# A change to a kernel

A Trainium2 kernel in raw Bass. Each change is traced through the code before it is run; then its result is given, and at the end why.

## The inputs

From the reference program:

~~~python
kernel_name = 'mk_cond_seq_d1_seqx_r2_edeae8'
_drawn_inputs = setup_inputs
def setup_inputs(seed: int=0):
    np.random.seed(seed)
    _w = jnp.asarray
    def _rec_inputs():
        import jax
        import jax.numpy as jnp
        _rk = jax.random.key(seed)
        x = -0.000125 + 0.9999 * jax.random.normal(jax.random.fold_in(_rk, 1), (16, 512, 512), jnp.float32)
        _lenS = 512 - jax.random.randint(jax.random.fold_in(_rk, 7), (16,), 0, max(1, 512 // 4) + 1, jnp.int32)
        _lenS2 = 512 - jax.random.randint(jax.random.fold_in(_rk, 8), (16,), 0, max(1, 512 // 4) + 1, jnp.int32)
        cond_256 = 0.0061147 + 1.02565 * jax.random.normal(jax.random.fold_in(_rk, 11), (16, 128), jnp.float32)
        return (x, cond_256)
    x, cond_256 = _rec_inputs()
    def _L0_cond_setup():
        import jax, jax.numpy as jnp
        import numpy as np
        DIM = 512
        BN = 128
        H = 128
        DELTA_SCALE = 0.1
        key = jax.random.key(seed)
        ks = jax.random.split(key, 10)
        B, L = (16, 1024)
        def init(k, shape, fan_in):
            bound = 1.0 / np.sqrt(fan_in)
            return jax.random.uniform(k, shape, jnp.float32, -bound, bound)
        return {'x': jax.random.normal(ks[0], (B, L, DIM), jnp.float32), 'h_lang': jax.random.normal(ks[1], (B, H), jnp.float32), 'Wd': init(ks[2], (BN, DIM), DIM), 'bd': init(ks[3], (BN,), DIM), 'Wu': init(ks[4], (DIM, BN), BN), 'bu': init(ks[5], (DIM,), BN), 'Wdd': init(ks[6], (BN * DIM, H), H), 'bdd': init(ks[7], (BN * DIM,), H), 'Wdu': init(ks[8], (DIM * BN, H), H), 'bdu': init(ks[9], (DIM * BN,), H)}
    _L0_cond_all = _L0_cond_setup()
    _L0_cond_in = {k: v for k, v in _L0_cond_all.items() if k in ('Wd', 'bd', 'Wu', 'bu', 'Wdd', 'bdd', 'Wdu', 'bdu')}
    del _L0_cond_all
    return {'x': x, 'cond_256': cond_256, 'L0_cond_Wd': _L0_cond_in['Wd'], 'L0_cond_bd': _L0_cond_in['bd'], 'L0_cond_Wu': _L0_cond_in['Wu'], 'L0_cond_bu': _L0_cond_in['bu'], 'L0_cond_Wdd': _L0_cond_in['Wdd'], 'L0_cond_bdd': _L0_cond_in['bdd'], 'L0_cond_Wdu': _L0_cond_in['Wdu'], 'L0_cond_bdu': _L0_cond_in['bdu']}
def setup_inputs(seed=0):
    import zlib
    import numpy as np
    out = dict(_drawn_inputs(seed))
    spreads = {}
    factors = {'L0_cond_bd': 4.969}
    for name, (base, spread) in spreads.items():
        noise = np.random.default_rng([zlib.crc32(name.encode()), seed]).standard_normal(out[name].shape)
        drawn = base * np.exp(spread * noise) if base else spread * noise
        out[name] = jnp.asarray(drawn.astype(out[name].dtype))
    for name, factor in factors.items():
        out[name] = (out[name] * factor).astype(out[name].dtype)
    return out
~~~

## The kernel

This version passes the check below.

~~~python
from contextlib import ExitStack
import concourse.bass as bass
from concourse import mybir
BATCH, SEQ, DIM, NECK, COND = 16, 512, 512, 128, 128
P = 128
DCH = DIM // P
CP = 2
GROUP = [6, 6, 4]
FIRST = [0, 6, 12]
GROUPS = len(GROUP)
QUAD = 32
NQ = P // QUAD
BANK = 512
PER = BANK // QUAD
TILE = NQ * BANK
TILES = NECK * DIM // TILE
PAIRS = TILES // 2
CH_TILES = TILES // DCH
CH_PAIRS = PAIRS // DCH
RING = 5
SLOTS = 4
SLOT_OF = [0, 1, 2, 3, 1, 2, 3]
MAIN_BANKS = 6
DELTA_SCALE = 0.1
def build(nc, wdd, wdu, bases, small, x, out):
    f32 = mybir.dt.float32
    ALU = mybir.AluOpType
    ACT = mybir.ActivationFunctionType
    with ExitStack() as ctx:
        def sbuf(name, shape):
            return ctx.enter_context(nc.sbuf_tensor(name, shape, f32))
        def sem(name):
            return ctx.enter_context(nc.semaphore(name))
        x_sb = sbuf("x_sb", [P, BATCH * DCH * SEQ])
        neck = sbuf("neck", [P, BATCH, DCH * NECK])
        wu = sbuf("wu", [P, 2, BATCH, P])
        ring = sbuf("ring", [P, RING, TILE])
        turned = sbuf("turned", [P, 2 * BANK])
        base = sbuf("base", [P, DIM])
        small_sb = sbuf("small_sb", [P, QUAD + 1 + DCH])
        cond_t = small_sb[:, 0:QUAD]
        bd_col = small_sb[:, QUAD:QUAD + 1]
        BU = QUAD + 1
        raw = wu[:, 1].rearrange("p b n -> p (b n)").rearrange("p (k n) -> p k n", k=4)
        gen_ps = ctx.enter_context(nc.psum_tensor("gen_ps", [P, 2 * BANK], f32))
        main_ps = [ctx.enter_context(nc.psum_tensor(f"main_ps{n}", [P, SEQ], f32)) for n in range(MAIN_BANKS)]
        bases_loaded = sem("bases_loaded")
        up_bases_loaded = sem("up_bases_loaded")
        small_loaded = sem("small_loaded")
        wdd_loaded = [sem(f"wdd_loaded{n}") for n in range(SLOTS)]
        wdd_end_loaded = [sem(f"wdd_end_loaded{n}") for n in range(2)]
        wdu_loaded = [sem(f"wdu_loaded{n}") for n in range(RING)]
        x_loaded = [[sem(f"x_loaded{g}_{c}") for c in range(DCH)] for g in range(GROUPS)]
        base_made = sem("base_made")
        generated = sem("generated")
        wdu_used = sem("wdu_used")
        gen_turned = sem("gen_turned")
        weights_ready = sem("weights_ready")
        down_done = sem("down_done")
        relu_done = sem("relu_done")
        up_done = sem("up_done")
        out_ready = sem("out_ready")
        out_stored = sem("out_stored")
        def x_at(g, c, b, n):
            at = ((FIRST[g] * DCH) + c * GROUP[g] + b) * SEQ
            return x_sb[:, at:at + n * SEQ]
        def x_col(c, b):
            g = 0 if b < FIRST[1] else 1 if b < FIRST[2] else 2
            return x_at(g, c, b - FIRST[g], 1)
        def wdd_slot(k):
            at = SLOT_OF[k] * 4 * TILE
            return x_sb[:, at:at + 4 * TILE]
        def wdd_cols(p, h, j):
            if p >= PAIRS - 2:
                return ring[:, 2 * (p - PAIRS + 2) + h, j * BANK:(j + 1) * BANK]
            at = (SLOT_OF[p // 2] * 4 + p % 2 * 2 + h) * TILE + j * BANK
            return x_sb[:, at:at + BANK]
        def store(eng, c, g, b, n):
            eng.wait_ge(out_ready, c * BATCH + FIRST[g] + b + n)
            at = (c * BATCH + FIRST[g]) * P * SEQ
            here = out[at:at + GROUP[g] * P * SEQ].rearrange("(p b l) -> p b l", p=P, b=GROUP[g])
            eng.dma_start(here[:, b:b + n, :], x_at(g, c, b, n).rearrange("p (b l) -> p b l", b=n))\
                .then_inc(out_stored, 16)
        def loads_and_stores(sp):
            def load_x(g, c, n):
                at = (FIRST[g] * DCH + c * GROUP[g]) * SEQ * P
                size = n * GROUP[g] * SEQ
                sp.dma_start(x_sb[:, at // P:at // P + size],
                             x[at:at + P * size].rearrange("(p n) -> p n", p=P)).then_inc(x_loaded[g][c], 16)
            def load_wdu(t):
                if t >= RING:
                    sp.wait_ge(wdu_used, t - RING + 1)
                sp.dma_start(ring[:, t % RING, :], wdu[t]).then_inc(wdu_loaded[t % RING], 16)
            def load_wdd(k):
                at = k * 4 * TILE * P
                sp.dma_start(wdd_slot(k), wdd[at:at + 4 * TILE * P].rearrange("(p n) -> p n", p=P))\
                    .then_inc(wdd_loaded[SLOT_OF[k]], 16)
            def load_wdd_end(e):
                at = (PAIRS - 2 + e) * 2 * TILE * P
                sp.dma_start(ring[:, 2 * e:2 * e + 2, :], wdd[at:at + 2 * TILE * P]
                             .rearrange("(p t n) -> p t n", p=P, t=2)).then_inc(wdd_end_loaded[e], 16)
            sp.dma_start(raw[:, 0:2, :], bases[0]).then_inc(bases_loaded, 16)
            for k in range(SLOTS):
                load_wdd(k)
            for k in range(SLOTS, 6):
                sp.wait_ge(generated, 2 * (k - 3) + 2)
                load_wdd(k)
            load_x(0, 0, 2)
            sp.wait_ge(generated, 8)
            load_wdd(6)
            sp.wait_ge(generated, 10)
            load_x(0, 2, 1)
            load_wdd_end(0)
            load_wdd_end(1)
            load_x(0, 3, 1)
            sp.wait_ge(generated, 12)
            load_x(1, 0, 2)
            sp.wait_ge(generated, PAIRS - 1)
            load_wdu(0)
            load_wdu(1)
            load_x(1, 2, 2)
            sp.wait_ge(generated, PAIRS)
            load_wdu(2)
            load_wdu(3)
            load_x(2, 0, 2)
            load_wdu(4)
            load_wdu(5)
            load_x(2, 2, 2)
            for t in range(6, TILES):
                load_wdu(t)
            store(sp, 1, 1, 0, 6)
            store(sp, 1, 2, 0, 4)
            store(sp, 2, 0, 0, 6)
        def products(pe):
            def gen_free(p):
                if p > 0:
                    pe.wait_ge(gen_turned, p)
            def gen_wdd(p):
                gen_free(p)
                if p >= PAIRS - 2:
                    pe.wait_ge(wdd_end_loaded[p - PAIRS + 2], 16)
                else:
                    pe.wait_ge(wdd_loaded[SLOT_OF[p // 2]], 16 * (p // 2 // SLOTS + 1))
                for h in range(2):
                    for j in range(NQ):
                        last = nc.tensor.matmul(gen_ps[QUAD * j:QUAD * j + QUAD, h * BANK:h * BANK + BANK],
                                                cond_t, wdd_cols(p, h, j), start=True, stop=True)
                last.then_inc(generated, 1)
            def gen_wdu(m):
                gen_free(PAIRS + m)
                for h in range(2):
                    t = 2 * m + h
                    pe.wait_ge(wdu_loaded[t % RING], 16 * (t // RING + 1))
                    for j in range(NQ):
                        last = nc.tensor.matmul(gen_ps[QUAD * j:QUAD * j + QUAD, h * BANK:h * BANK + BANK],
                                                cond_t, ring[:, t % RING, j * BANK:(j + 1) * BANK], start=True, stop=True)
                    last.then_inc(wdu_used, 1)
            def down(first, end, c, n):
                for b in range(first, end):
                    if c == 0 and b >= MAIN_BANKS:
                        pe.wait_ge(relu_done, b - MAIN_BANKS + 1)
                    for k in range(c, c + n):
                        last = nc.tensor.matmul(main_ps[b % MAIN_BANKS][:, :], neck[:, b, k * NECK:(k + 1) * NECK],
                                                x_col(k, b), start=(k == 0), stop=(k == DCH - 1))
                    if c + n == DCH:
                        last.then_inc(down_done, 1)
            def ups(c, first, end):
                for b in range(first, end):
                    u = c * BATCH + b
                    if u < MAIN_BANKS:
                        pe.wait_ge(relu_done, BATCH - MAIN_BANKS + u + 1)
                    else:
                        pe.wait_ge(out_ready, u - MAIN_BANKS + 1)
                    nc.tensor.matmul(main_ps[(BATCH + u) % MAIN_BANKS][:, :], wu[:, c % 2, b, :],
                                     neck[:, b, :], start=True, stop=True).then_inc(up_done, 1)
            pe.wait_ge(small_loaded, 16)
            for p in range(12):
                gen_wdd(p)
            pe.wait_ge(weights_ready, PAIRS // 2)
            pe.wait_ge(x_loaded[0][0], 16)
            down(0, 6, 0, 2)
            gen_wdd(12)
            gen_wdd(13)
            pe.wait_ge(weights_ready, 3 * PAIRS // 4)
            pe.wait_ge(x_loaded[0][2], 16)
            down(0, 3, 2, 1)
            gen_wdd(14)
            down(3, 6, 2, 1)
            gen_wdd(15)
            pe.wait_ge(weights_ready, PAIRS)
            pe.wait_ge(x_loaded[0][3], 16)
            down(0, 6, 3, 1)
            pe.wait_ge(x_loaded[1][0], 16)
            down(6, 12, 0, 2)
            gen_wdu(0)
            pe.wait_ge(x_loaded[1][2], 16)
            down(6, 12, 2, 2)
            gen_wdu(1)
            pe.wait_ge(x_loaded[2][0], 16)
            down(12, 16, 0, 2)
            gen_wdu(2)
            pe.wait_ge(x_loaded[2][2], 16)
            down(12, 14, 2, 2)
            gen_wdu(3)
            down(14, 16, 2, 2)
            gen_wdu(4)
            pe.wait_ge(weights_ready, PAIRS + CH_PAIRS)
            ups(0, 0, 4)
            gen_wdu(5)
            ups(0, 4, 8)
            gen_wdu(6)
            ups(0, 8, 12)
            gen_wdu(7)
            ups(0, 12, 16)
            gen_wdu(8)
            pe.wait_ge(weights_ready, PAIRS + 2 * CH_PAIRS)
            ups(1, 0, 4)
            gen_wdu(9)
            ups(1, 4, 8)
            gen_wdu(10)
            ups(1, 8, 12)
            gen_wdu(11)
            ups(1, 12, 16)
            gen_wdu(12)
            pe.wait_ge(weights_ready, PAIRS + 3 * CH_PAIRS)
            ups(2, 0, 4)
            gen_wdu(13)
            ups(2, 4, 9)
            gen_wdu(14)
            ups(2, 9, 13)
            gen_wdu(15)
            ups(2, 13, 16)
            pe.wait_ge(weights_ready, PAIRS + 4 * CH_PAIRS)
            ups(3, 0, 16)
        def weights_and_sums(dve):
            def make_base(which):
                nc.vector.scalar_tensor_tensor(out=base[:, :], in0=raw[:, 2 * which + 1, :], scalar=DELTA_SCALE,
                                               in1=raw[:, 2 * which, :], op0=ALU.mult, op1=ALU.add)\
                    .then_inc(base_made, 1)
                dve.wait_ge(base_made, which + 1)
            def weights(p, dst, col):
                if p < PAIRS:
                    dve.wait_ge(generated, p + 1)
                else:
                    dve.wait_ge(wdu_used, 2 * (p - PAIRS) + 2)
                if p > 0:
                    dve.wait_ge(weights_ready, p)
                nc.vector.transpose(turned[:, :], gen_ps[:, :]).then_inc(gen_turned, 1)
                dve.wait_ge(gen_turned, p + 1)
                delta = turned[:, :].rearrange("p (q b) -> p b q", b=QUAD)[:, 0:BATCH, :]
                nc.vector.scalar_tensor_tensor(out=dst, in0=delta, scalar=DELTA_SCALE,
                                               in1=base[:, col:col + 2 * PER].unsqueeze(1)
                                               .to_broadcast([P, BATCH, 2 * PER]),
                                               op0=ALU.mult, op1=ALU.add).then_inc(weights_ready, 1)
            def neck_weights(p):
                weights(p, neck[:, :, 2 * PER * p:2 * PER * p + 2 * PER], 2 * PER * p)
            def up_weights(m):
                col = 2 * PER * (m % CH_PAIRS)
                weights(PAIRS + m, wu[:, (m // CH_PAIRS) % 2, :, col:col + 2 * PER], 2 * PER * m)
            def add_xs(c, first, end):
                for b in range(first, end):
                    u = c * BATCH + b
                    dve.wait_ge(up_done, u + 1)
                    nc.vector.scalar_tensor_tensor(out=x_col(c, b), in0=main_ps[(BATCH + u) % MAIN_BANKS][:, :],
                                                   scalar=small_sb[:, BU + c:BU + c + 1], in1=x_col(c, b),
                                                   op0=ALU.add, op1=ALU.add).then_inc(out_ready, 1)
            dve.wait_ge(bases_loaded, 16)
            make_base(0)
            for p in range(PAIRS):
                neck_weights(p)
            dve.wait_ge(weights_ready, PAIRS)
            dve.wait_ge(up_bases_loaded, 16)
            make_base(1)
            for m in range(5):
                up_weights(m)
            add_xs(0, 0, 4)
            up_weights(5)
            add_xs(0, 4, 8)
            up_weights(6)
            add_xs(0, 8, 12)
            up_weights(7)
            add_xs(0, 12, 16)
            up_weights(8)
            add_xs(1, 0, 4)
            up_weights(9)
            add_xs(1, 4, 8)
            up_weights(10)
            add_xs(1, 8, 12)
            up_weights(11)
            add_xs(1, 12, 16)
            up_weights(12)
            add_xs(2, 0, 4)
            up_weights(13)
            add_xs(2, 4, 9)
            up_weights(14)
            add_xs(2, 9, 13)
            up_weights(15)
            add_xs(2, 13, 16)
            add_xs(3, 0, 16)
        def activations_and_stores(act):
            act.dma_start(small_sb[:, :], small).then_inc(small_loaded, 16)
            act.wait_ge(small_loaded, 16)
            act.wait_ge(generated, PAIRS - 1)
            act.dma_start(raw[:, 2:4, :], bases[1]).then_inc(up_bases_loaded, 16)
            def relu(b):
                act.wait_ge(down_done, b + 1)
                nc.scalar.activation(neck[:, b, :], main_ps[b % MAIN_BANKS][:, :], ACT.Relu, bias=bd_col)\
                    .then_inc(relu_done, 1)
            for b in range(BATCH):
                relu(b)
            store(act, 0, 0, 0, 6)
            store(act, 0, 1, 0, 6)
            store(act, 0, 2, 0, 4)
            store(act, 1, 0, 0, 6)
            store(act, 2, 1, 0, 6)
            store(act, 2, 2, 0, 4)
            store(act, 3, 0, 0, 6)
            store(act, 3, 1, 0, 6)
            store(act, 3, 2, 0, 2)
            store(act, 3, 2, 2, 2)
            act.wait_ge(out_stored, 16 * 13)
        loads_and_stores(nc.sync)
        products(nc.tensor)
        weights_and_sums(nc.vector)
        activations_and_stores(nc.scalar)
def kernel(x, cond_256, L0_cond_Wd, L0_cond_bd, L0_cond_Wu, L0_cond_bu, L0_cond_Wdd, L0_cond_bdd,
           L0_cond_Wdu, L0_cond_bdu):
    import numpy as np
    import concourse.bacc as bacc
    from concourse.bass_utils import run_bass_kernel_spmd
    def lay(a):
        return np.ascontiguousarray(a)
    Wd, bd, Wu, bu, Wdd, bdd, Wdu, bdu = (np.asarray(a) for a in (
        L0_cond_Wd, L0_cond_bd, L0_cond_Wu, L0_cond_bu, L0_cond_Wdd, L0_cond_bdd, L0_cond_Wdu, L0_cond_bdu))
    wdd = Wdd.reshape(CH_TILES, PER, DCH, NQ, QUAD, COND).transpose(2, 0, 5, 3, 1, 4).reshape(TILES, COND, TILE)
    wdu = Wdu.reshape(TILES, PER, NQ, QUAD, COND).transpose(0, 4, 2, 1, 3)
    bases = [a.reshape(NECK, DCH, P).transpose(2, 1, 0).reshape(P, DIM) for a in (Wd, bdd)]
    bases += [a.reshape(DIM, NECK).T for a in (Wu, bdu)]
    pad = np.zeros((COND, QUAD - BATCH), np.float32)
    chunks = np.asarray(x).transpose(0, 2, 1).reshape(BATCH, DCH, P, SEQ)
    pieces = [(FIRST[g], GROUP[g], (2, 1, 0, 3), chunks[:, c:c + n])
              for g, c, n in ((0, 0, 2), (0, 2, 1), (0, 3, 1), (1, 0, 2), (1, 2, 2), (2, 0, 2), (2, 2, 2))]
    arrays = {
        "wdd": np.concatenate([wdd[t:t + n].transpose(1, 0, 2).ravel()
                               for t, n in [(4 * k, 4) for k in range(7)] + [(28, 2), (30, 2)]]),
        "wdu": lay(wdu.reshape(TILES, COND, TILE)),
        "bases": lay(np.stack([np.concatenate(bases[0:2], axis=1), np.concatenate(bases[2:4], axis=1)]).reshape(2, P, 2, DIM)),
        "small": lay(np.concatenate([np.asarray(cond_256).T, pad, bd[:, None], bu.reshape(DCH, P).T], axis=1)),
        "x": np.concatenate([xt[f:f + n].transpose(*order).ravel() for f, n, order, xt in pieces]),
    }
    nc = bacc.Bacc("TRN2", target_bir_lowering=False, num_devices=1, dynamic_dma_scratch_size=1024)
    args = [nc.dram_tensor(n, a.shape, mybir.dt.from_np(a.dtype), kind="ExternalInput").ap()
            for n, a in arrays.items()]
    out = nc.dram_tensor("out", (BATCH * DIM * SEQ,), mybir.dt.float32, kind="ExternalOutput").ap()
    build(nc, *args, out)
    got = run_bass_kernel_spmd(nc, [arrays], core_ids=[0]).results[0]["out"]
    got = got.reshape(DCH, BATCH * P * SEQ)
    got = [got[:, FIRST[g] * P * SEQ:(FIRST[g] + GROUP[g]) * P * SEQ].reshape(DCH, P, GROUP[g], SEQ)
           .transpose(2, 3, 0, 1).reshape(GROUP[g], SEQ, DIM) for g in range(GROUPS)]
    return lay(np.concatenate(got))
~~~

## The check

Each version is built for the chip and then run in the instruction-level simulator with its race detector on. The run must end, and the outputs must be finite and agree with the reference within bounds. A version can fail by a data race, a semaphore race, a deadlock, NaN or inf, wrong values, a read of memory that it has not written, or a refusal by the build. The simulator fills memory that was never written with NaN and refuses most reads of bytes that still belong to an earlier tile. The race detector takes semaphore waits and drains, with what follows from them, as order. Queue order serves between TensorE's matmuls and transposes, except in the row-tile case below; on another engine it does not order a compute instruction's write after an earlier compute instruction's read, whatever the distance. It also counts as data races, when nothing orders them, two engines on one PSUM bank and 32-partition quadrant, reads included; two matmuls from different row tiles of one tiling mode into one bank and quadrant; and two Pool instructions in which different Q7 cores both read or both write the same 16 partitions, the cores being counted from each operand's start partition. A wait on an engine's compute instruction covers its earlier compute instructions. Most reads of SBUF or PSUM bytes last written under another tensor's name are refused, padding included.

## Change 1, to the kernel above

~~~diff
--- before.py
+++ after.py
@@ -17,7 +17,8 @@
 PAIRS = TILES // 2
 CH_TILES = TILES // DCH
 CH_PAIRS = PAIRS // DCH
-RING = 5
+RING = 3
+RUN = BATCH // CH_PAIRS
 SLOTS = 4
 SLOT_OF = [0, 1, 2, 3, 1, 2, 3]
 MAIN_BANKS = 6
@@ -33,16 +34,16 @@
             return ctx.enter_context(nc.semaphore(name))
         x_sb = sbuf("x_sb", [P, BATCH * DCH * SEQ])
         neck = sbuf("neck", [P, BATCH, DCH * NECK])
-        wu = sbuf("wu", [P, 2, BATCH, P])
-        ring = sbuf("ring", [P, RING, TILE])
-        turned = sbuf("turned", [P, 2 * BANK])
+        wu = sbuf("wu", [P, CH_PAIRS, RUN * P])
+        ring = sbuf("ring", [P, RING, 2 * TILE])
+        turned = [sbuf(f"turned{n}", [P, BANK]) for n in range(2)]
         base = sbuf("base", [P, DIM])
-        small_sb = sbuf("small_sb", [P, QUAD + 1 + DCH])
-        cond_t = small_sb[:, 0:QUAD]
-        bd_col = small_sb[:, QUAD:QUAD + 1]
-        BU = QUAD + 1
-        raw = wu[:, 1].rearrange("p b n -> p (b n)").rearrange("p (k n) -> p k n", k=4)
-        gen_ps = ctx.enter_context(nc.psum_tensor("gen_ps", [P, 2 * BANK], f32))
+        small_sb = sbuf("small_sb", [P, 2 * QUAD + 1 + DCH])
+        cond_t = [small_sb[:, h * QUAD:(h + 1) * QUAD] for h in range(2)]
+        BU = 2 * QUAD + 1
+        bd_col = small_sb[:, BU - 1:BU]
+        raw = wu[:, :, :].rearrange("p i n -> p (i n)").rearrange("p (k n) -> p k n", k=4)
+        gen_ps = [ctx.enter_context(nc.psum_tensor(f"gen_ps{n}", [P, BANK], f32)) for n in range(2)]
         main_ps = [ctx.enter_context(nc.psum_tensor(f"main_ps{n}", [P, SEQ], f32)) for n in range(MAIN_BANKS)]
         bases_loaded = sem("bases_loaded")
         up_bases_loaded = sem("up_bases_loaded")
@@ -53,7 +54,6 @@
         x_loaded = [[sem(f"x_loaded{g}_{c}") for c in range(DCH)] for g in range(GROUPS)]
         base_made = sem("base_made")
         generated = sem("generated")
-        wdu_used = sem("wdu_used")
         gen_turned = sem("gen_turned")
         weights_ready = sem("weights_ready")
         down_done = sem("down_done")
@@ -61,6 +61,10 @@
         up_done = sem("up_done")
         out_ready = sem("out_ready")
         out_stored = sem("out_stored")
+        def wu_of(c, b):
+            if c % 2 == 0:
+                return wu[:, b // RUN, :].rearrange("p (d b) -> p b d", b=RUN)[:, b % RUN, :]
+            return wu[:, :, :].rearrange("p j (k b) -> p b (j k)", b=BATCH)[:, b, :]
         def x_at(g, c, b, n):
             at = ((FIRST[g] * DCH) + c * GROUP[g] + b) * SEQ
             return x_sb[:, at:at + n * SEQ]
@@ -72,7 +76,8 @@
             return x_sb[:, at:at + 4 * TILE]
         def wdd_cols(p, h, j):
             if p >= PAIRS - 2:
-                return ring[:, 2 * (p - PAIRS + 2) + h, j * BANK:(j + 1) * BANK]
+                at = h * TILE + j * BANK
+                return ring[:, p - PAIRS + 2, at:at + BANK]
             at = (SLOT_OF[p // 2] * 4 + p % 2 * 2 + h) * TILE + j * BANK
             return x_sb[:, at:at + BANK]
         def store(eng, c, g, b, n):
@@ -87,18 +92,18 @@
                 size = n * GROUP[g] * SEQ
                 sp.dma_start(x_sb[:, at // P:at // P + size],
                              x[at:at + P * size].rearrange("(p n) -> p n", p=P)).then_inc(x_loaded[g][c], 16)
-            def load_wdu(t):
-                if t >= RING:
-                    sp.wait_ge(wdu_used, t - RING + 1)
-                sp.dma_start(ring[:, t % RING, :], wdu[t]).then_inc(wdu_loaded[t % RING], 16)
+            def load_wdu(m):
+                if m >= RING:
+                    sp.wait_ge(generated, PAIRS + m - RING + 1)
+                sp.dma_start(ring[:, m % RING, :], wdu[m]).then_inc(wdu_loaded[m % RING], 16)
             def load_wdd(k):
                 at = k * 4 * TILE * P
                 sp.dma_start(wdd_slot(k), wdd[at:at + 4 * TILE * P].rearrange("(p n) -> p n", p=P))\
                     .then_inc(wdd_loaded[SLOT_OF[k]], 16)
             def load_wdd_end(e):
                 at = (PAIRS - 2 + e) * 2 * TILE * P
-                sp.dma_start(ring[:, 2 * e:2 * e + 2, :], wdd[at:at + 2 * TILE * P]
-                             .rearrange("(p t n) -> p t n", p=P, t=2)).then_inc(wdd_end_loaded[e], 16)
+                sp.dma_start(ring[:, e, :], wdd[at:at + 2 * TILE * P].rearrange("(p n) -> p n", p=P))\
+                    .then_inc(wdd_end_loaded[e], 16)
             sp.dma_start(raw[:, 0:2, :], bases[0]).then_inc(bases_loaded, 16)
             for k in range(SLOTS):
                 load_wdd(k)
@@ -117,24 +122,21 @@
             load_x(1, 0, 2)
             sp.wait_ge(generated, PAIRS - 1)
             load_wdu(0)
-            load_wdu(1)
             load_x(1, 2, 2)
             sp.wait_ge(generated, PAIRS)
+            load_wdu(1)
+            load_x(2, 0, 2)
             load_wdu(2)
-            load_wdu(3)
-            load_x(2, 0, 2)
-            load_wdu(4)
-            load_wdu(5)
             load_x(2, 2, 2)
-            for t in range(6, TILES):
-                load_wdu(t)
+            for m in range(3, PAIRS):
+                load_wdu(m)
             store(sp, 1, 1, 0, 6)
             store(sp, 1, 2, 0, 4)
             store(sp, 2, 0, 0, 6)
         def products(pe):
             def gen_free(p):
-                if p > 0:
-                    pe.wait_ge(gen_turned, p)
+                if p >= 2:
+                    pe.wait_ge(gen_turned, p - 1)
             def gen_wdd(p):
                 gen_free(p)
                 if p >= PAIRS - 2:
@@ -143,18 +145,18 @@
                     pe.wait_ge(wdd_loaded[SLOT_OF[p // 2]], 16 * (p // 2 // SLOTS + 1))
                 for h in range(2):
                     for j in range(NQ):
-                        last = nc.tensor.matmul(gen_ps[QUAD * j:QUAD * j + QUAD, h * BANK:h * BANK + BANK],
-                                                cond_t, wdd_cols(p, h, j), start=True, stop=True)
+                        last = nc.tensor.matmul(gen_ps[p % 2][QUAD * j:QUAD * j + QUAD, :], cond_t[h],
+                                                wdd_cols(p, h, j), start=(h == 0), stop=(h == 1))
                 last.then_inc(generated, 1)
             def gen_wdu(m):
                 gen_free(PAIRS + m)
+                pe.wait_ge(wdu_loaded[m % RING], 16 * (m // RING + 1))
                 for h in range(2):
-                    t = 2 * m + h
-                    pe.wait_ge(wdu_loaded[t % RING], 16 * (t // RING + 1))
                     for j in range(NQ):
-                        last = nc.tensor.matmul(gen_ps[QUAD * j:QUAD * j + QUAD, h * BANK:h * BANK + BANK],
-                                                cond_t, ring[:, t % RING, j * BANK:(j + 1) * BANK], start=True, stop=True)
-                    last.then_inc(wdu_used, 1)
+                        at = h * TILE + j * BANK
+                        last = nc.tensor.matmul(gen_ps[m % 2][QUAD * j:QUAD * j + QUAD, :], cond_t[h],
+                                                ring[:, m % RING, at:at + BANK], start=(h == 0), stop=(h == 1))
+                last.then_inc(generated, 1)
             def down(first, end, c, n):
                 for b in range(first, end):
                     if c == 0 and b >= MAIN_BANKS:
@@ -171,7 +173,7 @@
                         pe.wait_ge(relu_done, BATCH - MAIN_BANKS + u + 1)
                     else:
                         pe.wait_ge(out_ready, u - MAIN_BANKS + 1)
-                    nc.tensor.matmul(main_ps[(BATCH + u) % MAIN_BANKS][:, :], wu[:, c % 2, b, :],
+                    nc.tensor.matmul(main_ps[(BATCH + u) % MAIN_BANKS][:, :], wu_of(c, b),
                                      neck[:, b, :], start=True, stop=True).then_inc(up_done, 1)
             pe.wait_ge(small_loaded, 16)
             for p in range(12):
@@ -204,59 +206,50 @@
             gen_wdu(3)
             down(14, 16, 2, 2)
             gen_wdu(4)
-            pe.wait_ge(weights_ready, PAIRS + CH_PAIRS)
-            ups(0, 0, 4)
-            gen_wdu(5)
-            ups(0, 4, 8)
-            gen_wdu(6)
-            ups(0, 8, 12)
-            gen_wdu(7)
-            ups(0, 12, 16)
-            gen_wdu(8)
-            pe.wait_ge(weights_ready, PAIRS + 2 * CH_PAIRS)
-            ups(1, 0, 4)
-            gen_wdu(9)
-            ups(1, 4, 8)
-            gen_wdu(10)
-            ups(1, 8, 12)
-            gen_wdu(11)
-            ups(1, 12, 16)
-            gen_wdu(12)
-            pe.wait_ge(weights_ready, PAIRS + 3 * CH_PAIRS)
-            ups(2, 0, 4)
-            gen_wdu(13)
-            ups(2, 4, 9)
-            gen_wdu(14)
-            ups(2, 9, 13)
-            gen_wdu(15)
-            ups(2, 13, 16)
-            pe.wait_ge(weights_ready, PAIRS + 4 * CH_PAIRS)
-            ups(3, 0, 16)
+            for c in range(DCH):
+                pe.wait_ge(weights_ready, PAIRS + (c + 1) * CH_PAIRS)
+                for i in range(CH_PAIRS):
+                    ups(c, i * RUN, (i + 1) * RUN)
+                    g = (c + 1) * CH_PAIRS + i + 1
+                    if g < PAIRS:
+                        gen_wdu(g)
         def weights_and_sums(dve):
             def make_base(which):
                 nc.vector.scalar_tensor_tensor(out=base[:, :], in0=raw[:, 2 * which + 1, :], scalar=DELTA_SCALE,
                                                in1=raw[:, 2 * which, :], op0=ALU.mult, op1=ALU.add)\
                     .then_inc(base_made, 1)
                 dve.wait_ge(base_made, which + 1)
-            def weights(p, dst, col):
-                if p < PAIRS:
-                    dve.wait_ge(generated, p + 1)
-                else:
-                    dve.wait_ge(wdu_used, 2 * (p - PAIRS) + 2)
-                if p > 0:
-                    dve.wait_ge(weights_ready, p)
-                nc.vector.transpose(turned[:, :], gen_ps[:, :]).then_inc(gen_turned, 1)
+            def turn(p):
+                dve.wait_ge(generated, p + 1)
+                if p >= 2:
+                    dve.wait_ge(weights_ready, p - 1)
+                nc.vector.transpose(turned[p % 2][:, :], gen_ps[p % 2][:, :]).then_inc(gen_turned, 1)
+            def neck_weights(p):
+                turn(p)
                 dve.wait_ge(gen_turned, p + 1)
-                delta = turned[:, :].rearrange("p (q b) -> p b q", b=QUAD)[:, 0:BATCH, :]
-                nc.vector.scalar_tensor_tensor(out=dst, in0=delta, scalar=DELTA_SCALE,
+                col = 2 * PER * p
+                delta = turned[p % 2][:, :].rearrange("p (k b) -> p b k", b=BATCH)
+                nc.vector.scalar_tensor_tensor(out=neck[:, :, col:col + 2 * PER], in0=delta, scalar=DELTA_SCALE,
                                                in1=base[:, col:col + 2 * PER].unsqueeze(1)
                                                .to_broadcast([P, BATCH, 2 * PER]),
                                                op0=ALU.mult, op1=ALU.add).then_inc(weights_ready, 1)
-            def neck_weights(p):
-                weights(p, neck[:, :, 2 * PER * p:2 * PER * p + 2 * PER], 2 * PER * p)
-            def up_weights(m):
-                col = 2 * PER * (m % CH_PAIRS)
-                weights(PAIRS + m, wu[:, (m // CH_PAIRS) % 2, :, col:col + 2 * PER], 2 * PER * m)
+            def up_place(m):
+                p = PAIRS + m
+                dve.wait_ge(gen_turned, p + 1)
+                if m >= CH_PAIRS:
+                    dve.wait_ge(up_done, (m - CH_PAIRS + 1) * RUN)
+                c, j = divmod(m, CH_PAIRS)
+                mine = base[:, 2 * PER * m:2 * PER * (m + 1)]
+                if c % 2 == 0:
+                    dst = wu[:, :, :].rearrange("p r (k j b) -> p j k r b", j=CH_PAIRS, b=RUN)[:, j]
+                    delta = turned[p % 2][:, :].rearrange("p (k r b) -> p k r b", r=CH_PAIRS, b=RUN)
+                    mine = mine.unsqueeze(2).unsqueeze(3).to_broadcast([P, 2 * PER, CH_PAIRS, RUN])
+                else:
+                    dst = wu[:, j, :].rearrange("p (k b) -> p k b", b=BATCH)
+                    delta = turned[p % 2][:, :].rearrange("p (k b) -> p k b", b=BATCH)
+                    mine = mine.unsqueeze(2).to_broadcast([P, 2 * PER, BATCH])
+                nc.vector.scalar_tensor_tensor(out=dst, in0=delta, scalar=DELTA_SCALE, in1=mine,
+                                               op0=ALU.mult, op1=ALU.add).then_inc(weights_ready, 1)
             def add_xs(c, first, end):
                 for b in range(first, end):
                     u = c * BATCH + b
@@ -271,32 +264,18 @@
             dve.wait_ge(weights_ready, PAIRS)
             dve.wait_ge(up_bases_loaded, 16)
             make_base(1)
-            for m in range(5):
-                up_weights(m)
-            add_xs(0, 0, 4)
-            up_weights(5)
-            add_xs(0, 4, 8)
-            up_weights(6)
-            add_xs(0, 8, 12)
-            up_weights(7)
-            add_xs(0, 12, 16)
-            up_weights(8)
-            add_xs(1, 0, 4)
-            up_weights(9)
-            add_xs(1, 4, 8)
-            up_weights(10)
-            add_xs(1, 8, 12)
-            up_weights(11)
-            add_xs(1, 12, 16)
-            up_weights(12)
-            add_xs(2, 0, 4)
-            up_weights(13)
-            add_xs(2, 4, 9)
-            up_weights(14)
-            add_xs(2, 9, 13)
-            up_weights(15)
-            add_xs(2, 13, 16)
-            add_xs(3, 0, 16)
+            for m in range(CH_PAIRS):
+                turn(PAIRS + m)
+                up_place(m)
+            turn(PAIRS + CH_PAIRS)
+            for c in range(DCH):
+                for i in range(CH_PAIRS):
+                    g = (c + 1) * CH_PAIRS + i
+                    add_xs(c, i * RUN, (i + 1) * RUN)
+                    if g < PAIRS:
+                        up_place(g)
+                    if g + 1 < PAIRS:
+                        turn(PAIRS + g + 1)
         def activations_and_stores(act):
             act.dma_start(small_sb[:, :], small).then_inc(small_loaded, 16)
             act.wait_ge(small_loaded, 16)
@@ -332,10 +311,12 @@
         return np.ascontiguousarray(a)
     Wd, bd, Wu, bu, Wdd, bdd, Wdu, bdu = (np.asarray(a) for a in (
         L0_cond_Wd, L0_cond_bd, L0_cond_Wu, L0_cond_bu, L0_cond_Wdd, L0_cond_bdd, L0_cond_Wdu, L0_cond_bdu))
-    wdd = Wdd.reshape(CH_TILES, PER, DCH, NQ, QUAD, COND).transpose(2, 0, 5, 3, 1, 4).reshape(TILES, COND, TILE)
-    wdu = Wdu.reshape(TILES, PER, NQ, QUAD, COND).transpose(0, 4, 2, 1, 3)
+    wdd = Wdd.reshape(CH_PAIRS, PER, 2, DCH, NQ, QUAD, COND).transpose(3, 0, 2, 6, 4, 1, 5).reshape(TILES, COND, TILE)
+    d_of = np.concatenate([[c * P + (4 * k + j if c % 2 == 0 else 2 * PER * j + k) for k in range(2 * PER)]
+                           for c in range(DCH) for j in range(CH_PAIRS)])
+    wdu = Wdu.reshape(DIM, NECK, COND)[d_of].reshape(PAIRS, PER, 2, NQ, QUAD, COND).transpose(0, 5, 2, 3, 1, 4)
     bases = [a.reshape(NECK, DCH, P).transpose(2, 1, 0).reshape(P, DIM) for a in (Wd, bdd)]
-    bases += [a.reshape(DIM, NECK).T for a in (Wu, bdu)]
+    bases += [a.reshape(DIM, NECK)[d_of].T for a in (Wu, bdu)]
     pad = np.zeros((COND, QUAD - BATCH), np.float32)
     chunks = np.asarray(x).transpose(0, 2, 1).reshape(BATCH, DCH, P, SEQ)
     pieces = [(FIRST[g], GROUP[g], (2, 1, 0, 3), chunks[:, c:c + n])
@@ -343,9 +324,9 @@
     arrays = {
         "wdd": np.concatenate([wdd[t:t + n].transpose(1, 0, 2).ravel()
                                for t, n in [(4 * k, 4) for k in range(7)] + [(28, 2), (30, 2)]]),
-        "wdu": lay(wdu.reshape(TILES, COND, TILE)),
+        "wdu": lay(wdu.reshape(PAIRS, COND, 2 * TILE)),
         "bases": lay(np.stack([np.concatenate(bases[0:2], axis=1), np.concatenate(bases[2:4], axis=1)]).reshape(2, P, 2, DIM)),
-        "small": lay(np.concatenate([np.asarray(cond_256).T, pad, bd[:, None], bu.reshape(DCH, P).T], axis=1)),
+        "small": lay(np.concatenate([np.asarray(cond_256).T, pad, pad, np.asarray(cond_256).T, bd[:, None], bu.reshape(DCH, P).T], axis=1)),
         "x": np.concatenate([xt[f:f + n].transpose(*order).ravel() for f, n, order, xt in pieces]),
     }
     nc = bacc.Bacc("TRN2", target_bir_lowering=False, num_devices=1, dynamic_dma_scratch_size=1024)
~~~

### Trace

1. Hunks in order.
 - Constants: `RING = 3`, `RUN = 4`.
 - Buffers: `wu` becomes one [P,4,512] buffer. `ring` has 3 slots of 4096 columns. `turned` and `gen_ps` become two one-bank halves. `small_sb` has 69 columns, `cond_t` is a list, and `raw` covers all of `wu`.
 - `wdu_used` is removed, and `wu_of` is added.
 - Loads: `wdd_cols`, `load_wdd_end` and `load_wdu` go by pair, gated on `generated`.
 - Products: `gen_free` is two deep. The generator matmuls accumulate over h. The `ups` order becomes a loop.
 - DVE: `turn`, `neck_weights`, `up_place` and a new schedule.
 - Host: new `wdd`, `wdu`, `d_of`, bases and small layouts.

2. Space, in bytes per partition: x 131072 + neck 32768 + wu 8192 + ring 49152 + turned 4096 + base 2048 + small 276 = 227604. Active 229376 less the 1024 scratch is 228352, so a few hundred bytes remain. PSUM: two `gen_ps` plus six `main_ps`, one bank each, is 8. Both fit.

3. Accumulation in a generator bank. For h=0 the stationary operand is cond then 16 zero columns; for h=1 it is 16 zero columns then cond. Host `small` is cond, pad, pad, cond, bd, bu: 16+16+16+16+1+4 = 69, with `bd_col` at 64 and `BU` at 65, which match. Each quadrant gets `start=(h == 0)` then `stop=(h == 1)`. Does the start on quadrant j=1 clear quadrant 0? The Trainium skill's PSUM page limits the clear to the bank × the quadrants written, so no. The second matmul adds zeros on rows 0-15 and the h=1 product on rows 16-31. The four matmuls of one h differ by column tile, with K=128 throughout, so no row tiles differ.

4. Layout after the 32×32 transpose. Row 32j+16h+b, column 32·blk+q becomes partition 32j+q, column 32·blk+16h+b = 16k+b with k = 2·blk+h. Host `wdd`: n = 32·cp+2·per+h, transposed to (DCH, CH_PAIRS, h, COND, NQ, PER, QUAD), which gives tile 2p+h and column j·512+per·32+q. `neck_weights` reads "(k b) -> b k" into columns 32p to 32p+31, where `base` has c·128+n. Values agree. `wdu` reshapes to (16,16,2,4,32,128) and transposes to (pair, COND, h, NQ, PER, QUAD), matching `at = h * TILE + j * BANK`.

5. Up weights, even c. `dst` addresses r·512+16k+4j+b, and `wu_of` reads batch 4r+b at d·4+b in row r. So d = 4k+j, and `d_of` says `4 * k + j`. `delta` index 16k+4r+b is 16k+batch. Odd c: `dst` is j·512+16k+b, and `wu_of` merges (j k) with strides 512 and 16 over 32 values of k (32·16 = 512, so it merges), giving d = 32j+k. `d_of` says `2 * PER * j + k`. Bases are permuted by the same `d_of`, and `mine` takes columns 32m to 32m+31. Output channels are therefore in natural order, so `bu` stays valid.

6. Is each new operand legal? The even `dst` is a partition dim plus three free dims (32, 4, 4 with steps 16, 512, 1); `mine` has steps 1, 0, 0. The skill's DVE state page speaks of three 3-D patterns for the two-tensor form, and its SBUF page of a 4-D layout; three free dims fit that as read. All later dims remain inside one partition. SBUF inputs start at partition 0. The strided stationary operands have one free dim of 128, with step 4 or 16.

7. Generator hand-off. PE: `pe.wait_ge(gen_turned, p - 1)` before p. For p=2 it needs `turn(0)`, the last reader of `gen_ps[0]`; for p=31 it needs 30, that is `turn(29)`. PAIRS is even, so `gen_ps[m % 2]` is the same half as p%2. DVE: `generated` ≥ p+1, incremented after the h=1, j=3 matmul; matmuls complete in order. While DVE reads one bank PE writes the other, so banks stay apart. `turned[p % 2]`: `dve.wait_ge(weights_ready, p - 1)` covers the reader for pair p-2, and each reader waits `gen_turned` ≥ p+1.

8. Ring. `wdd_end` uses slots 0 and 1 for pairs 14 and 15. `load_wdu(0)` follows `generated` ≥ 15, `load_wdu(1)` follows ≥ 16, and slot 2 was unused. m=3 waits 17 (gen_wdu(0)); m=15 waits 29 (gen_wdu(12), p=28). PE waits 16·(m//3+1): 16, 32 at m=3, 96 at m=15. Could two increments of one slot be in flight together? No: load m follows the matmuls that waited for load m-3. The x loads keep their earlier `generated` gates, and `generated` still counts 1 per wdd pair.

9. `raw` over `wu`. The second bases DMA writes columns 1024-2047 of the flat `wu`; does `up_place(0)` overwrite it before use? `make_base(1)` waits `up_bases_loaded`, then its own `base_made` 2, before any `up_place`. `base` itself is rewritten after `weights_ready` 16. Closed.

10. Single `wu` reused while PE reads it, which is the sharp place. m=4 writes row 0 under `up_done` ≥ 4; row 0 holds chunk 0's batches 0-3, done at 4. m=7: row 3, 16. m=8 writes offsets 0-3 of every group of 16 in all rows, which are chunk 1's batches 0-3; its wait is (8-4+1)·4 = 20 = 16+4. m=11: 32. m=12 writes row 0, chunk 2's batches 0-3, wait 36. m=15: 48. Each write hits just the freed batches. Earlier DVE writes to those bytes are ordered through PE's `weights_ready` wait (20, 24, 28, 32) and `up_done`.

11. Can the new orders lock? PE issues gen_wdu(0..4), needing at most `gen_turned` 19, and DVE turns 16-19 during its first loop, then 20. PE waits 20, runs ups(0,0,4), gen_wdu(5) (needs 20 turned), ups(0,4,8) with `out_ready` up to 2, from add_xs(0,0,4). DVE then places 4 and turns 21, needing gen_wdu(5), already issued. PE at ups(0,8,12) needs `out_ready` 6, behind turn(21) only. Chunk 1 needs 24, that is `up_place(7)`, needing turn(23), gen_wdu(7) (issued at i=2) and `up_done` 16. Last: gen_wdu(15) at c=2, i=2; turn(31) after `up_place(14)`; `up_place(15)` at `up_done` 48, then chunk 3's wait 32. No cycle.

12. Removed `wdu_used` has no remaining user: the DVE and SP waits now use `generated`. Main bank reuse still waits on `relu_done` or `out_ready`, and 13 stores still match `16 * 13`.

13. Forecast: nothing found fails. The riskiest access is `up_place` writing the one `wu` buffer under live matmul reads, closed by `dve.wait_ge(up_done, (m - CH_PAIRS + 1) * RUN)` with the alternating layouts. Residual doubt is a builder refusal of the three-free-dim operands.

Verdict before the run: it passes the check (chance of passing: 88 in 100).

### Result

The version was refused by the build.

~~~text
AssertionError: scalar_tensor_tensor: in1 lowers to [[512, 128], [1, 32], [0, 4], [0, 4]], which has 3 free dimensions of more than one element; the compiler back end takes at most two besides the partition dimension (contiguous dimensions merge: slice or rearrange the operand so that they do, or issue one scalar_tensor_tensor per outer index) (the compiler back end: "ScalarTensorTensor instruction requires 2D or 3D inputs")
  line 336, in kernel: build(nc, *args, out)
  line 303, in build: weights_and_sums(nc.vector)
  line 269, in weights_and_sums: up_place(m)
  line 251, in up_place: nc.vector.scalar_tensor_tensor(out=dst, in0=delta, scalar=DELTA_SCALE, in1=mine,
~~~

## Why change 1 failed

Another version passed the same check. Against the failing version (the hunks that bear on the fault; 3 others are left out):

~~~diff
--- before.py
+++ after.py
@@ -19,6 +19,7 @@
 CH_PAIRS = PAIRS // DCH
 RING = 3
 RUN = BATCH // CH_PAIRS
+DEALT = [i * RUN + r for r in range(RUN) for i in range(BATCH // RUN)]
 SLOTS = 4
 SLOT_OF = [0, 1, 2, 3, 1, 2, 3]
 MAIN_BANKS = 6
@@ -63,8 +65,8 @@
         out_stored = sem("out_stored")
         def wu_of(c, b):
             if c % 2 == 0:
-                return wu[:, b // RUN, :].rearrange("p (d b) -> p b d", b=RUN)[:, b % RUN, :]
-            return wu[:, :, :].rearrange("p j (k b) -> p b (j k)", b=BATCH)[:, b, :]
+                return wu[:, b // RUN, b % RUN * P:(b % RUN + 1) * P]
+            return wu[:, :, :].rearrange("p j (k b) -> p b (j k)", b=BATCH)[:, DEALT.index(b), :]
         def x_at(g, c, b, n):
             at = ((FIRST[g] * DCH) + c * GROUP[g] + b) * SEQ
             return x_sb[:, at:at + n * SEQ]
@@ -151,10 +153,11 @@
             def gen_wdu(m):
                 gen_free(PAIRS + m)
                 pe.wait_ge(wdu_loaded[m % RING], 16 * (m // RING + 1))
+                cond = cond_t if m // CH_PAIRS % 2 == 0 else cond_dealt
                 for h in range(2):
                     for j in range(NQ):
                         at = h * TILE + j * BANK
-                        last = nc.tensor.matmul(gen_ps[m % 2][QUAD * j:QUAD * j + QUAD, :], cond_t[h],
+                        last = nc.tensor.matmul(gen_ps[m % 2][QUAD * j:QUAD * j + QUAD, :], cond[h],
                                                 ring[:, m % RING, at:at + BANK], start=(h == 0), stop=(h == 1))
                 last.then_inc(generated, 1)
             def down(first, end, c, n):
@@ -241,9 +244,9 @@
                 c, j = divmod(m, CH_PAIRS)
                 mine = base[:, 2 * PER * m:2 * PER * (m + 1)]
                 if c % 2 == 0:
-                    dst = wu[:, :, :].rearrange("p r (k j b) -> p j k r b", j=CH_PAIRS, b=RUN)[:, j]
-                    delta = turned[p % 2][:, :].rearrange("p (k r b) -> p k r b", r=CH_PAIRS, b=RUN)
-                    mine = mine.unsqueeze(2).unsqueeze(3).to_broadcast([P, 2 * PER, CH_PAIRS, RUN])
+                    dst = wu[:, :, :].rearrange("p i n -> p (i n)").rearrange("p (b k j) -> p j b k", b=BATCH, j=CH_PAIRS)[:, j]
+                    delta = turned[p % 2][:, :].rearrange("p (k b) -> p b k", b=BATCH)
+                    mine = mine.unsqueeze(1).to_broadcast([P, BATCH, 2 * PER])
                 else:
                     dst = wu[:, j, :].rearrange("p (k b) -> p k b", b=BATCH)
                     delta = turned[p % 2][:, :].rearrange("p (k b) -> p k b", b=BATCH)
~~~

The rule comes from the message: a `scalar_tensor_tensor` operand may have at most two free dimensions of more than one element besides the partition dimension, once contiguous dimensions have merged.

In `up_place`, for even `c`, `mine.unsqueeze(2).unsqueeze(3).to_broadcast([P, 2 * PER, CH_PAIRS, RUN])` has free counts 32, 4 and 4. The message prints it as `[[512, 128], [1, 32], [0, 4], [0, 4]]` and counts three. `dst` in that branch also has three: k step 16, r step 512, b step 1, with no pair contiguous, since 4·1 is not 512 and 4·512 is not 16. `delta` merges, because r step 4 is 4 elements of step 1. The build names `in1`; whether it would also refuse `dst` is not shown, since the message speaks of inputs. The first call, `up_place(0)`, is already even.

The repair rewrites the even branch as `p j b k`: `dst` has 16 batches of step 128 and 32 values of step 4, `delta` is `p b k`, and `mine` is broadcast to `[P, BATCH, 2 * PER]`. Each has at most two free dimensions; `dst` even merges to one, since 32·4 is 128. That stores batches contiguously, so `wu_of` changes. An even pair now rewrites every fourth column, so the odd layout must put the four batches of one run in those columns: `DEALT` and `cond_dealt` reorder its batches. This cures the cause.

On a chip. The build refuses this version, so no program exists and nothing reaches a chip.

The trace in hindsight. Step 6 asked the right question and closed it wrongly. It wrote down "three free dims (32, 4, 4 with steps 16, 512, 1)" and `mine` with "steps 1, 0, 0", then accepted them: "three free dims fit that as read". The skill's phrase `s3s3d3_tt` (three 3-D patterns) stands under immediates, as a layout that has none, so it is not the form of an instruction with `scalar=DELTA_SCALE`. If 3-D is taken as the message takes it, partition included, it leaves two free dimensions, which would have refused the operand. The 4-D layout on the SBUF page is the general operand form and permits nothing for this instruction.

The printed code gave a warning: the earlier `scalar_tensor_tensor` calls use at most two free dimensions, as in `[P, BATCH, 2 * PER]`; the even branch alone adds a third.

The last step did name this as the residual doubt, but ranked it below the `wu` reuse. The other steps' wait counts hold on recount, and so do the 227604 bytes.

To carry over. When a change re-lays an operand of `scalar_tensor_tensor`, merge contiguous dimensions and count what remains in `in0` and `in1`, and hold `out` to the same count: the build takes at most two free dimensions above one element in an input, broadcast steps of 0 included.
